# A change to a kernel

A Trainium2 kernel in raw Bass. Each change is traced through the code before it is run; then its result is given, and at the end why.

## The inputs

The reference program's inputs, by name, type and shape:

~~~text
L0_attn_hidden_states: float32 [2, 1024, 128]
L0_attn_in_proj_w: float32 [512, 128]
L0_attn_conv_w: float32 [256, 4]
L0_attn_conv_b: float32 [256]
L0_attn_out_proj_w: float32 [128, 256]
L0_attn_log_dt: float32 [256]
L0_attn_A_re: float32 [256, 16]
L0_attn_A_im: float32 [256, 16]
L0_attn_C_re: float32 [256, 16]
L0_attn_C_im: float32 [256, 16]
L0_attn_D_skip: float32 [256]
L0_ffn_wqkv: float32 [2, 128, 1536]
L0_ffn_q_scale: float32 [2, 64]
L0_ffn_k_scale: float32 [2, 64]
L0_ffn_wo: float32 [2, 512, 128]
L0_ffn_ln_g: float32 [2, 128]
L0_ffn_ln_b: float32 [2, 128]
L0_ffn_w1: float32 [2, 128, 682]
L0_ffn_b1: float32 [2, 682]
L0_ffn_w2: float32 [2, 341, 128]
L0_ffn_b2: float32 [2, 128]
~~~

## The kernel

This version passes the check below. Parts that the changes do not touch are left out, as marked.

~~~python
from contextlib import ExitStack
import numpy as np
import concourse.bass as bass
from concourse import mybir
F32 = mybir.dt.float32
BF16 = mybir.dt.bfloat16
ALU = mybir.AluOpType
ACT = mybir.ActivationFunctionType
AX = mybir.AxisListType
P = 128
B, N = 2, 1024
T = B * N
TILES = T // P
SEQ_TILES = N // P
CHUNK = 512
CHUNKS = T // CHUNK
D = 128
H, DH = 8, 64
INNER = H * DH
WIN = 64
DEPTH = 2
HID = D * 4 * 2 // 3
HB = [(f, min(P, HID - f)) for f in range(0, HID, P)]
EPS = 1e-5
MASKED = -1e38
C_ID, C_CEN, C_ONE, C_FLAG, C_W = 0, P, 2 * P, 3 * P, 3 * P + TILES
NPAR = 10
INITS = 8
DIN, NS = 2 * D, 16
GC = P // NS
GR = DIN // GC
TV = list(range(16)) + [16 * a for a in range(8)] + [16 * a + 1 for a in range(8)] + [P]
NTV = len(TV)
SEL = 2 * P - GC
TRING = 2
ARENA = 37920
MIX_LOADS = 8
PI_A = 6.28125
PI_B = float(np.float32(np.round((2 * np.pi - PI_A) * 2 ** 20) / 2 ** 20))
PI_C = float(np.float32(2 * np.pi - PI_A - PI_B))
PI_IN = 3.1415925
MAGIC = 1.5 * 2 ** 23
T_BANKS = 2
def bc(ap, shape):
    return ap.to_broadcast(list(shape))
def build(nc, ins, kpad, out):
    with ExitStack() as ctx:
        def sb(name, shape, dt=F32):
            return ctx.enter_context(nc.sbuf_tensor(name, shape, dt))
        def sem(name):
            return ctx.enter_context(nc.semaphore(name))
# ... lines 52 to 59 left out
        x_main = sb("x_main", [P, T])
        xa = sb("xa", [P, 1 + T])
# ... lines 62 to 79 left out
            def take(*shape):
                nonlocal at
                n = int(np.prod(shape))
                ap = arena[:, at:at + n]
                at += n
                assert at <= ARENA, at
                names = "abcde"[:len(shape)]
                if len(shape) > 1:
                    ap = ap.rearrange(f"p ({' '.join(names)}) -> p {' '.join(names)}",
                                      **{k: v_ for k, v_ in zip(names, shape)})
                return ap
            return take
        common = 2 * CHUNK + CHUNK
        ln = (par[:, 0:1], par[:, 1:2])
# ... lines 94 to 96 left out
        rot_a = take(DEPTH, TILES, 2, DH)
        rot_b = take(DEPTH, TILES, 2, DH)
        raw_c = take(SEQ_TILES, 2, DH)
        raw_s = take(SEQ_TILES, 2, DH)
        qks = take(DEPTH, 2, DH)
# ... lines 102 to 130 left out
        yz = rbd.rearrange("p a b c d e -> p (a b c d e)").rearrange("p (a b) -> p a b", a=4)
        ipw = take(2 * DIN)
        opw = take(2, D)
        sel = take(SEL)
        tv = take(NTV)
# ... lines 136 to 145 left out
        bank = [ctx.enter_context(nc.psum_tensor(f"bank{i}", [P, CHUNK], F32)) for i in range(8)]
        QK = [bank[0], bank[1]]
        SC = [bank[2], bank[3]]
        TB = [bank[4], bank[5]]
        OB = [bank[6], bank[7]]
        WO = bank[7][:, 384:512]
        s_const = sem("s_const")
        s_mask = sem("s_mask")
        s_raw = sem("s_raw")
        s_x = sem("s_x")
        s_wa = sem("s_wa")
        s_wf = sem("s_wf")
        s_rot = sem("s_rot")
        s_init = sem("s_init")
        s_hs = sem("s_hs")
        s_qk = sem("s_qk")
        s_sq = sem("s_sq")
        s_t12 = sem("s_t12")
        s_ss = sem("s_ss")
# ... lines 165 to 182 left out
        s_sqf = sem("s_sqf")
# ... lines 184 to 194 left out
        s_xa = sem("s_xa")
        s_mac = sem("s_mac")
# ... lines 197 to 225 left out
        s_op = sem("s_op")
        s_mix = sem("s_mix")
        s_out = sem("s_out")
        K_SLOT = {(0, 0): 0, (1, 0): 1, (1, 1): 2, (0, 1): 3}
        def xa_count(layers, m):
            return (layers + 2 * m + 1) * CHUNKS
        def t_before(s):
            if isinstance(s, int):
                return sum(len(t_names(r)) for r in range(s))
            return t_before(4) + 6 * (s - 4)
        def t_base(lx):
            return lx * (6 * TILES)
        def steps(eng, step):
            for s in range(4):
                step(s, s % 2)
            with eng.Fori(0, (TILES - 4) // 2) as i:
                step(2 * i + 4, 0)
                step(2 * i + 5, 1)
            for s in range(TILES, TILES + 4):
                step(s, s % 2)
        def past(s, lag):
            return not isinstance(s, int) or s >= lag
        def live(s, lag):
            return not isinstance(s, int) or 0 <= s - lag < TILES
        def t_names(s):
            lags = (("oT", 4), ("qT", 2), ("kT", 2), ("pT0", 3), ("pT1", 3), ("v", 1))
            return [n for n, lag in lags if live(s, lag)]
        def t_uses(s):
            even = t_before(s if isinstance(s, int) else 4) % 2
            return {n: (t_before(s) + j, (even + j) % 2) for j, n in enumerate(t_names(s))}
        def norm_banks(c, ways):
            return (bank[0], bank[1]) if ways == 1 else (bank[c % 2], bank[2 + c % 2])
        def norm_shift(dve, n, n_plain, c, src, ready):
            k = (n - n_plain) * CHUNKS + c
            if c > 1:
                dve.wait_ge(s_cen, n * CHUNKS + c - 1)
            first = int(c % (N // CHUNK) == 0)
            at = c * CHUNK + 1
            dve.wait_ge(*ready)
            dve.tensor_copy(hsh[0:64, c % 2, :], src[0:64, at:at + CHUNK])
            if first:
                dve.memset(hsh[64:128, c % 2, 0:1], 0.0)
            dve.tensor_copy(hsh[64:128, c % 2, first:CHUNK],
                            src[64:128, at - 1 + first:at - 1 + CHUNK]).then_inc(s_hsh, 1)
        def norm_center(pe, n, c, ways, rhs, ready):
            pe.wait_ge(*ready)
            if c >= ways:
                pe.wait_ge(s_csb, n * CHUNKS + c + 1 - ways)
            pe.matmul(norm_banks(c, ways)[0][:, :], center, rhs, start=True, stop=True).then_inc(s_cen, 1)
        def norm_square(act, n, c, ways, dst, off):
            k = n * CHUNKS + c
            src = norm_banks(c, ways)[0]
            act.wait_ge(s_cen, k + 1)
            if c > 1:
                act.wait_ge(s_var, k - 1)
            act.activation(sqf[:, c % 2, :], src[:, :], ACT.Square).then_inc(s_sqf, 1)
            act.activation(dst[:, off + c * CHUNK:off + (c + 1) * CHUNK], src[:, :], ACT.Copy).then_inc(s_csb, 1)
        def norm_var(pe, n, c, ways):
            k = n * CHUNKS + c
            pe.wait_ge(s_sqf, k + 1)
            if c >= ways:
                pe.wait_ge(s_yn, k + 1 - ways)
            for j in range(4):
                last = pe.matmul(norm_banks(c, ways)[1][:, j:j + 1], sqf[:, c % 2, j * P:(j + 1) * P],
                                 ones[:, 0:1], start=True, stop=True, skip_group_check=True)
            last.then_inc(s_var, 1)
        def norm_vare(dve, n, c, ways):
            dve.wait_ge(s_var, n * CHUNKS + c + 1)
            dve.tensor_scalar(vare[:, 4 * c:4 * c + 4], norm_banks(c, ways)[1][:, 0:4], 1.0 / D, EPS,
                              ALU.mult, ALU.add).then_inc(s_vare, 1)
        def norm_pow(pool, n, c):
            pool.wait_ge(s_vare, n * CHUNKS + c + 1)
            pool.tensor_tensor(rstd[:, 4 * c:4 * c + 4], vare[:, 4 * c:4 * c + 4], exp_half[:, 0:4],
                               ALU.pow).then_inc(s_rstd, 1)
        def norm_diag(dve, n, c):
            k = n * CHUNKS + c
            dve.wait_ge(s_rstd, k + 1)
            if c:
                dve.wait_ge(s_rb, k)
            dve.tensor_tensor(diag[:, :, :], bc(ident.unsqueeze(1), (P, 4, P)),
                              bc(rstd[:, 4 * c:4 * c + 4].unsqueeze(2), (P, 4, P)), ALU.mult).then_inc(s_diag, 1)
        def norm_spread(pe, n, c, ways):
            pe.wait_ge(s_diag, n * CHUNKS + c + 1)
            pe.matmul(norm_banks(c, ways)[1][:, :], ones, diag[:, :, :].rearrange("p a b -> p (a b)"),
                      start=True, stop=True).then_inc(s_rb, 1)
        def norm_scale(dve, n, c, ways, dst, off, gb):
            k = n * CHUNKS + c
            dve.wait_ge(s_rb, k + 1)
            dve.wait_ge(s_csb, k + 1)
            d = dst[:, off + c * CHUNK:off + (c + 1) * CHUNK]
            dve.tensor_tensor(d, d, norm_banks(c, ways)[1][:, :], ALU.mult).then_inc(s_yn, 1)
            dve.wait_ge(s_yn, k + 1)
            if gb is not None:
                dve.tensor_scalar(d, d, gb[0], gb[1], ALU.mult, ALU.add).then_inc(s_y, 1)
            else:
                dve.sem_inc(s_y, 1)
                dve.sem_inc(s_xa, 1)
        def norm_pe(pe, n, src, ready):
            for k in range(CHUNKS + 2):
                if k < CHUNKS:
                    norm_center(pe, n, k, 2, src[:, k * CHUNK:(k + 1) * CHUNK], ready(k))
                if 1 <= k <= CHUNKS:
                    norm_var(pe, n, k - 1, 2)
                if k >= 2:
                    norm_spread(pe, n, k - 2, 2)
        def norm_act(act, n, dst, off):
            for c in range(CHUNKS):
                norm_square(act, n, c, 2, dst, off)
        def norm_pool(pool, n):
            for c in range(CHUNKS):
                norm_pow(pool, n, c)
        def norm_dve(dve, n, dst, off, gb):
            for k in range(CHUNKS + 1):
                if k < CHUNKS:
                    norm_vare(dve, n, k, 2)
                if k:
                    norm_diag(dve, n, k - 1)
                    norm_scale(dve, n, k - 1, 2, dst, off, gb)
        def tail_chunk(s):
            return s - TILES if isinstance(s, int) and TILES <= s < TILES + CHUNKS - 1 else None
        def attention_pe(pe, lx, n):
            pe.wait_ge(s_wa, (lx + 1) * 32)
            base, tb = lx * TILES, t_base(lx)
            def done(s, lag):
                return base + s - lag + 1
            def take(uses, name):
                n, b = uses[name]
                if not isinstance(n, int) or n >= T_BANKS:
                    pe.wait_ge(s_Tf, tb + n - 1)
                return TB[b]
            def step(s, p):
                uses = t_uses(s)
                c = tail_chunk(s)
                if c is not None:
                    if c == 0:
                        pe.wait_ge(s_sq, base + TILES)
# ... lines 362 to 385 left out
                    last.then_inc(s_T, 1)
                def prob_t(r):
                    bk = take(uses, f"pT{r}")
                    for j in range(4):
                        last = pe.transpose(bk[:, j * P:(j + 1) * P], prob[:, r, j, :], ident)
                    last.then_inc(s_T, 1)
                if live(s, 3):
                    pe.wait_ge(s_exp, done(s, 3))
                    prob_t(0)
                if live(s, 4):
                    pe.wait_ge(s_Tf, tb + uses["oT"][0] + 1)
                    for j in range(4):
                        last = pe.matmul(WO, wo[:, j, :], oT[:, j, :], start=(j == 0), stop=(j == 3),
                                         skip_group_check=True)
                    last.then_inc(s_wo, 1)
                if live(s, 3):
                    prob_t(1)
                if c is not None:
                    norm_var(pe, n, c, 1)
                if live(s, 2):
# ... lines 406 to 408 left out
                    for r in range(2):
                        pe.matmul(SC[r][:, :], ident_bf[:, :],
                                  bc(masks[:, bass.ds(s - 2, 1), :], (P, 4, P)),
                                  start=True, stop=False, skip_group_check=True)
                    for hb in range(4):
                        for w in range(2):
                            ka = K_SLOT[(p, 0)]
                            kb = K_SLOT[(p, 1)] if w else K_SLOT[(1 - p, 1)]
                            for r in range(2):
                                last = pe.matmul(
                                    SC[r][WIN * w:WIN * (w + 1), hb * P:(hb + 1) * P],
                                    qT[DH * r:DH * (r + 1), hb, WIN * w:WIN * (w + 1)],
                                    kT[DH * r:DH * (r + 1), hb, ka:kb + 1:kb - ka, :],
                                    start=False, stop=True, skip_group_check=True)
                    last.then_inc(s_sc, 1)
# ... lines 424 to 431 left out
                        pe.wait_ge(s_on, done(s, 4))
                        pe.wait_ge(s_res, done(s, 4))
                    q = 1 - p
                    for h in range(H):
                        for w, vv in ((0, vmix[q]), (1, v[q])):
                            last = pe.matmul(OB[h // 4][WIN * w:WIN * (w + 1), (h % 4) * 65:(h % 4 + 1) * 65],
                                             pT[:, h % 2, h // 2, WIN * w:WIN * (w + 1)], vv[:, h, :],
                                             start=True, stop=True, skip_group_check=True)
                    last.then_inc(s_pv, 1)
                if c is not None:
                    norm_spread(pe, n, c, 1)
            steps(pe, step)
        def attention_act(act, lx, n):
            base, tb = lx * TILES, t_base(lx)
            def done(s, lag):
                return base + s - lag + 1
            def empty(uses, name, dst, pattern, **sizes):
                n, b = uses[name]
                act.wait_ge(s_T, tb + n + 1)
                act.activation(dst, TB[b][:, :].rearrange(pattern, **sizes), ACT.Copy).then_inc(s_Tf, 1)
            def step(s, p):
                uses = t_uses(s)
                if live(s, 4):
                    empty(uses, "oT", oT, "p (j c) -> p j c", j=4)
                if tail_chunk(s) is not None:
                    norm_square(act, n, tail_chunk(s), 1, y, 0)
                if live(s, 2):
                    empty(uses, "qT", qT, "p (j c) -> p j c", j=4)
                    a, c = K_SLOT[(p, 0)], K_SLOT[(p, 1)]
                    empty(uses, "kT", kT[:, :, a:c + 1:c - a, :], "p (j h c) -> p j h c", j=4, h=2)
                if live(s, 3):
                    for r in range(2):
                        empty(uses, f"pT{r}", pT[:, r, :, :], "p (j c) -> p j c", j=4)
                if live(s, 0):
                    if past(s, 2):
                        act.wait_ge(s_ss, done(s, 2))
                    for j in range(2):
                        act.wait_ge(s_t12, 2 * (base + s) + j + 1)
                        last = act.activation(sq[p][:, j * INNER:(j + 1) * INNER], QK[j][:, :], ACT.Square)
                    last.then_inc(s_sq, 1)
                if live(s, 2):
                    act.wait_ge(s_mx, done(s, 2))
                    for r in range(2):
                        for j in range(4):
                            last = act.activation(prob[:, r, j, :], SC[r][:, j * P:(j + 1) * P], ACT.Exp,
                                                  bias=mx[:, 4 * r + j:4 * r + j + 1])
                    last.then_inc(s_exp, 1)
                if live(s, 1):
                    if past(s, 3):
                        act.wait_ge(s_pv, done(s, 3))
                    if past(s, 2):
                        act.wait_ge(s_vm, done(s, 2))
                    empty(uses, "v", v[1 - p][:, :, 0:DH], "p (h c) -> p h c", h=H)
            steps(act, step)
        def attention_dve(dve, lx, l, n):
            base, tb = lx * TILES, t_base(lx)
            def done(s, lag):
                return base + s - lag + 1
            def stage(s, p):
                if past(s, 2):
                    dve.wait_ge(s_T, tb + t_before(s))
                dve.tensor_tensor(hs[p][64:128, 0:1], xa[64:128, bass.ds(s * P, 1)],
                                  flag[64:128, bass.ds(s, 1)], ALU.mult)
                dve.tensor_copy(hs[p][0:64, :], xa[0:64, bass.ds(s * P + 1, P)])
                dve.tensor_copy(hs[p][64:128, 1:P], xa[64:128, bass.ds(s * P + 1, P - 1)]).then_inc(s_hs, 1)
            def shift(c):
                norm_shift(dve, n, n - lx, c, xb, (s_res, base + (c + 1) * (CHUNK // P)))
            def step(s, p):
# ... lines 500 to 520 left out
                if live(s, 1):
                    dve.wait_ge(s_sq, done(s, 1))
                    dve.tensor_reduce(ssum[:, :], sq[1 - p].rearrange("p (h d) -> p h d", d=DH), AX.X,
                                      ALU.add).then_inc(s_ss, 1)
                if live(s, 0):
                    if past(s, 2):
                        dve.wait_ge(s_qkn, done(s, 2))
                    row = l * TILES + s
                    ta = rot_a.rearrange("p l t a d -> p (l t) a d")[:, bass.ds(row, 1), :, :]
                    tbb = rot_b.rearrange("p l t a d -> p (l t) a d")[:, bass.ds(row, 1), :, :]
                    for j in range(2):
                        dve.wait_ge(s_qk, 2 * (base + s) + j + 1)
                        src = QK[j][:, :].rearrange("p (h d) -> p h d", h=H)
                        o1 = t1[p][:, j * INNER:(j + 1) * INNER].rearrange("p (h d) -> p h d", h=H)
                        o2 = t2[p][:, j * INNER:(j + 1) * INNER].rearrange("p (h d) -> p h d", h=H)
                        dve.tensor_tensor(o1, src, bc(ta[:, :, j, :], (P, H, DH)), ALU.mult)
                        dve.tensor_tensor(o2[:, :, 0:32], src[:, :, 32:64], bc(tbb[:, :, j, 0:32], (P, H, 32)),
                                          ALU.mult)
                        dve.tensor_tensor(o2[:, :, 32:64], src[:, :, 0:32], bc(tbb[:, :, j, 32:64], (P, H, 32)),
                                          ALU.mult).then_inc(s_t12, 1)
                        if j == 0 and live(s, 1):
                            clip(s)
                elif live(s, 1):
                    clip(s)
                if c is not None:
                    norm_vare(dve, n, c, 1)
                if live(s, 4):
                    dve.wait_ge(s_wo, done(s, 4))
                    t = s - 4
                    dve.tensor_tensor(xb[:, bass.ds(t * P + 1, P)], xa[:, bass.ds(t * P + 1, P)], WO,
                                      ALU.add).then_inc(s_res, 1)
                if live(s, 2):
                    dve.wait_ge(s_sc, done(s, 2))
                    if past(s, 3):
                        dve.wait_ge(s_exp, done(s, 3))
                    for r in range(2):
                        last = dve.tensor_reduce(mx[:, 4 * r:4 * r + 4], SC[r][:, :].rearrange("p (h d) -> p h d", d=P),
                                                 AX.X, ALU.max, negate=True)
                    last.then_inc(s_mx, 1)
                if c is not None:
                    if c < CHUNKS - 2:
                        shift(c + 1)
                    norm_diag(dve, n, c)
                    norm_scale(dve, n, c, 1, y, 0, ln)
                if isinstance(s, int) and s == TILES + 3:
                    shift(CHUNKS - 1)
            def clip(s):
                dve.wait_ge(s_ss, done(s, 1))
                if past(s, 2):
                    dve.wait_ge(s_rn, done(s, 2))
                dve.tensor_scalar(smax[:, :], ssum[:, :], 1e-24, None, ALU.max).then_inc(s_ssm, 1)
            steps(dve, step)
        def attention_pool(pool, lx, n):
            base, tb = lx * TILES, t_base(lx)
            def done(s, lag):
                return base + s - lag + 1
            def step(s, p):
                if live(s, 1):
# ... lines 579 to 584 left out
                    if live(s, 2):
                        pool.wait_ge(s_T, tb + t_uses(s)["kT"][0] + 1)
                    pool.tensor_tensor(qkn.rearrange("p (h d) -> p h d", d=DH),
                                       t1[1 - p].rearrange("p (h d) -> p h d", d=DH),
                                       bc(rn[:, :].unsqueeze(2), (P, 2 * H, DH)), ALU.mult).then_inc(s_qkn, 1)
                if live(s, 0):
                    pool.wait_ge(s_t12, 2 * done(s, 0))
                    pool.tensor_tensor(t1[p], t1[p], t2[p], ALU.add).then_inc(s_add, 1)
                if tail_chunk(s) is not None:
                    norm_pow(pool, n, tail_chunk(s))
            steps(pool, step)
        FB = len(HB)
        LAST = CHUNKS - 1
        def up(u):
            return bank[2 + 2 * (u % 2)], bank[3 + 2 * (u % 2)]
        def ffn_pe(pe, lx, n, m):
            pe.wait_ge(s_wf, (lx + 1) * (16 * (FB + 2)))
            pe.wait_ge(s_exp, (lx + 1) * TILES)
            pe.wait_ge(s_Tf, t_base(lx + 1))
# ... lines 604 to 606 left out
            def down(u):
                c, f = divmod(u, FB)
                _, w = HB[f]
                if f == 0:
                    if c > 1:
                        pe.wait_ge(s_xa, xa_count(lx, m) + c - 1)
                pe.wait_ge(s_hid, kb + u + 1)
                last = pe.matmul(bank[6 + c % 2][:, :], w2[0:w, f, :], hid[0:w, u % 2, :],
                                 start=(f == 0), stop=(f == FB - 1))
                last.then_inc(s_down, 1)
# ... lines 617 to 634 left out
        def ffn_act(act, lx, n):
            kb = lx * (CHUNKS * FB)
            norm_square(act, n, LAST, 1, y, 0)
            for u in range(CHUNKS * FB):
                c, f = divmod(u, FB)
                _, w = HB[f]
                act.wait_ge(s_ag, kb + u + 1)
                if u > 1:
                    act.wait_ge(s_hid, kb + u - 1)
                act.activation(gel[0:w, u % 2, :], up(u)[1][0:w, :], ACT.Gelu,
                               bias=par[0:w, 7 + f:8 + f]).then_inc(s_gel, 1)
        def ffn_dve(dve, lx, n):
            kb = lx * (CHUNKS * FB)
            norm_vare(dve, n, LAST, 1)
            def finish(c):
                dve.wait_ge(s_down, kb + (c + 1) * FB)
                sl = slice(1 + c * CHUNK, 1 + (c + 1) * CHUNK)
                dve.scalar_tensor_tensor(out=xa[:, sl], in0=bank[6 + c % 2][:, :], scalar=par[:, 2:3],
                                         in1=xb[:, sl], op0=ALU.add, op1=ALU.add).then_inc(s_xa, 1)
            for u in range(CHUNKS * FB):
                c, f = divmod(u, FB)
                _, w = HB[f]
                dve.wait_ge(s_gel, kb + u + 1)
                if u > 1:
                    dve.wait_ge(s_down, kb + u - 1)
                dve.scalar_tensor_tensor(out=hid[0:w, u % 2, :], in0=up(u)[0][0:w, :],
                                         scalar=par[0:w, 4 + f:5 + f], in1=gel[0:w, u % 2, :],
                                         op0=ALU.add, op1=ALU.mult).then_inc(s_hid, 1)
                if u == 0:
                    norm_diag(dve, n, LAST)
                if u == 1:
                    norm_scale(dve, n, LAST, 1, y, 0, ln)
                if f == 0 and c:
                    finish(c - 1)
            finish(CHUNKS - 1)
        def layer_norm_index(m, l):
            return 4 * m + 1 + l
        def outer(m):
            return 4 * m
        def main_ready(m):
            return lambda c: (s_x, 16) if m == 0 else (s_mix, CHUNKS)
        def masks_dve(dve):
            dve.tensor_copy(ident_bf[:, :], ident)
            for t in range(0, TILES, SEQ_TILES):
                dve.tensor_copy(masks[:, t, :], raw_m[:, 0, :])
                last = dve.tensor_copy(masks[:, t + 1:t + SEQ_TILES, :], bc(raw_m[:, 1:2, :], (P, SEQ_TILES - 1, P)))
            last.then_inc(s_mask, 1)
        def rotary_dve(dve, m):
            dve.wait_ge(s_raw, 48 * (m + 1))
            for l in range(DEPTH):
                for half in range(B):
                    t = slice(half * SEQ_TILES, (half + 1) * SEQ_TILES)
                    for tab, raw, to, fro in ((rot_a, raw_c, slice(0, DH), slice(0, DH)),
                                              (rot_b, raw_s, slice(0, 32), slice(32, 64)),
                                              (rot_b, raw_s, slice(32, 64), slice(0, 32))):
                        last = dve.tensor_tensor(tab[:, l, t, :, to], raw[:, :, :, to],
                                                 bc(qks[:, l, :, fro].unsqueeze(1), (P, SEQ_TILES, 2, to.stop - to.start)),
                                                 ALU.mult)
            last.then_inc(s_rot, 1)
            dve.wait_ge(s_rot, m + 1)
        def macaron_pe(pe, m):
            norm_pe(pe, outer(m), x_main, main_ready(m))
            with pe.Fori(0, DEPTH) as l:
                lx = l + DEPTH * m
                attention_pe(pe, lx, layer_norm_index(m, l))
                ffn_pe(pe, lx, layer_norm_index(m, l), m)
        def macaron_act(act, m):
            norm_act(act, outer(m), xa, 1)
            with act.Fori(0, DEPTH) as l:
                lx = l + DEPTH * m
                attention_act(act, lx, layer_norm_index(m, l))
                ffn_act(act, lx, layer_norm_index(m, l))
        def macaron_dve(dve, m):
            rotary_dve(dve, m)
            norm_dve(dve, outer(m), xa, 1, None)
            with dve.Fori(0, DEPTH) as l:
                lx = l + DEPTH * m
                dve.wait_ge(s_y, layer_norm_index(m, l) * CHUNKS)
                dve.wait_ge(s_wf, (lx + 1) * (16 * (FB + 2)))
                attention_dve(dve, lx, l, layer_norm_index(m, l))
                ffn_dve(dve, lx, layer_norm_index(m, l))
            dve.wait_ge(s_xa, xa_count(DEPTH * (m + 1), m))
            dve.scalar_tensor_tensor(out=x_main[:, :], in0=xa[:, 1:1 + T], scalar=0.5, in1=x_main[:, :],
                                     op0=ALU.mult, op1=ALU.add).then_inc(s_mac, 1)
        def macaron_pool(pool, m):
            norm_pool(pool, outer(m))
            with pool.Fori(0, DEPTH) as l:
                lx = l + DEPTH * m
                pool.wait_ge(s_y, layer_norm_index(m, l) * CHUNKS)
                pool.wait_ge(s_xa, xa_count(lx, m))
                attention_pool(pool, lx, layer_norm_index(m, l))
                norm_pow(pool, layer_norm_index(m, l), LAST)
        NMIX = outer(0) + 3
        def mixer_pe(pe):
            pe.wait_ge(s_mc, 16 * MIX_LOADS)
            pe.wait_ge(s_g, 1)
            pe.wait_ge(s_mac, 1)
            for g in range(GR):
                q, half = g % (P // GC), g // (P // GC)
                last = pe.matmul(bank[7][:, half * P:(half + 1) * P], sel[:, P - GC - GC * q:2 * P - GC - GC * q],
                                 g_t[:, 0, g, :], start=(q == 0), stop=(q == P // GC - 1), skip_group_check=True)
            last.then_inc(s_kk, 1)
            for c in range(2):
                pe.wait_ge(s_row, c + 1)
                row = pre[1].rearrange("p (g t) -> p g t", g=GR)
                for k in range(GR // 4):
                    n = c * (GR // 4) + k
                    if n > 1:
                        pe.wait_ge(s_ve, n - 1)
                    for j in range(4):
                        last = pe.transpose(bank[n % 2][:, j * P:(j + 1) * P], row[:, 4 * k + j, :], ident)
                    last.then_inc(s_vt, 1)
            pe.wait_ge(s_ve, 2 * (GR // 4))
            norm_pe(pe, NMIX, x_main, lambda c: (s_mac, 1))
            pe.wait_ge(s_ipk, 1)
            u = 0
            for e in range(4):
                for c in range(CHUNKS):
                    if e == 0:
                        pe.wait_ge(s_y, NMIX * CHUNKS + CHUNKS)
                        pe.wait_ge(s_csb, (NMIX + 1) * CHUNKS)
                    if u > 1:
                        pe.wait_ge(s_silu, u - 1)
                    bk = bank[u % 2]
                    at = 1 + c * CHUNK
                    if e < 2:
                        for k in range(4):
                            cut = k if c % 2 == 0 else 0
                            last = pe.matmul(bk[:, cut:CHUNK], ipk[:, 3 - k, e * P:(e + 1) * P],
                                             xa[:, at + cut - k:at + CHUNK - k], start=(k == 0), stop=(k == 3),
                                             skip_group_check=True)
                    else:
                        last = pe.matmul(bk[:, :], ipw[:, e * P:(e + 1) * P], xa[:, at:at + CHUNK],
                                         start=True, stop=True)
                    last.then_inc(s_in, 1)
# ... lines 770 to 791 left out
            for q in range(GR // 4):
# ... lines 793 to 795 left out
                for j in range(4):
                    g = 4 * q + j
                    pe.wait_ge(s_toep[g % TRING], 16 * (g // TRING + 1))
                    for c in range(2):
                        pe.matmul(bank[6 + q % 2][:, j * P:(j + 1) * P], g_t[:, c, g, :],
                                  rbd[:, q % 2, c, j, :, :].rearrange("p h t -> p (h t)"),
                                  start=(c == 0), stop=False, skip_group_check=True)
                    for hh in range(GC):
                        last = pe.matmul(bank[6 + q % 2][:, j * P + hh * TILES:j * P + (hh + 1) * TILES],
                                         toep[:, g % TRING, hh, :], x_tok[:, g * GC + hh, :],
                                         start=False, stop=True, skip_group_check=True)
                    last.then_inc(s_yg, 1)
            pe.wait_ge(s_ye, GR // 4)
            def project(c):
                pe.wait_ge(s_yz, 2 * c + 2)
                if c > 1:
                    pe.wait_ge(s_mix, c - 1)
                for blk in range(2):
                    last = pe.matmul(bank[2 + c % 2][:, :], opw[:, blk, :], yz[:, 2 * (c % 2) + blk, :],
                                     start=(blk == 0), stop=(blk == 1))
                last.then_inc(s_op, 1)
            for c in range(CHUNKS):
                for blk in range(2):
                    n = 2 * c + blk
                    if n > 1:
                        pe.wait_ge(s_yz, n - 1)
                    for j in range(4):
                        last = pe.transpose(bank[n % 2][:, j * P:(j + 1) * P],
                                            ysb[:, blk * P:(blk + 1) * P, 4 * c + j], ident)
                    last.then_inc(s_yt, 1)
                if c:
                    project(c - 1)
            project(CHUNKS - 1)
        def mixer_act(act):
# ... lines 830 to 854 left out
            for n in range(2 * CHUNKS):
                blk, c = divmod(n, CHUNKS)
                act.wait_ge(s_xt, n + 1)
                act.activation(x_tok[:, blk * P:(blk + 1) * P, 4 * c:4 * c + 4].rearrange("p h t -> p t h"),
                               bank[2 + n % 2][:, :].rearrange("p (t h) -> p t h", t=4), ACT.Copy).then_inc(s_xe, 1)
            for q in range(GR // 4):
                act.wait_ge(s_yg, 4 * q + 4)
                act.activation(ysb[:, 4 * q * GC:4 * (q + 1) * GC, :].rearrange("p h t -> p (h t)"),
                               bank[6 + q % 2][:, :], ACT.Copy).then_inc(s_ye, 1)
        def mixer_dve(dve):
            linked = [0]
            def link(ins):
                linked[0] += 1
                ins.then_inc(s_link, 1)
                dve.wait_ge(s_link, linked[0])
            dve.wait_ge(s_mc, 16 * MIX_LOADS)
# ... lines 871 to 873 left out
            a_re, a_im, c_re, c_im = (prm[:, i, :] for i in range(1, 5))
            dve.tensor_tensor(ipk, cw, bc(ipw[:, 0:DIN].unsqueeze(1), (P, 4, DIN)), ALU.mult).then_inc(s_ipk, 1)
            dve.wait_ge(s_dt, 1)
            dve.tensor_tensor(ar, dt, a_re, ALU.mult)
# ... lines 878 to 881 left out
            tvb = bc(tv.unsqueeze(1), (P, GR, NTV))
            dve.tensor_tensor(gt(pre[0][:, 0:n_t]), bc(ar.unsqueeze(2), (P, GR, NTV)), tvb, ALU.mult).then_inc(s_tr, 1)
            link(dve.tensor_tensor(gt(ph), bc(ai.unsqueeze(2), (P, GR, NTV)), tvb, ALU.mult))
            for c, quarter in ((1, 0.0), (0, 0.25)):
# ... lines 886 to 958 left out
            link(dve.tensor_copy(kp[:, :, P - 1:2 * P - 1], bank[7][:, 0:2 * P].rearrange("p (a t) -> p a t", a=2)))
            tt(kp[:, :, P - 1:P], kp[:, :, P - 1:P], chp[:, 2:4].unsqueeze(2), ALU.add).then_inc(s_kp, 1)
            norm_dve(dve, NMIX, xa, 1, None)
            dve.wait_ge(s_kd, 16)
            for n in range(2 * (GR // 4)):
# ... lines 964 to 968 left out
                tt(t4, bank[4 + n % 2][:, :].rearrange("p (g h t) -> p g h t", g=4, h=GC),
                   bc(blockd.unsqueeze(1).unsqueeze(3), (P, 4, GC, TILES)), ALU.mult).then_inc(s_um, 1)
                dve.wait_ge(s_um, n + 1)
                dve.tensor_reduce(ust[:, c, 4 * q:4 * q + 4, :], t4.rearrange("p g h t -> p g t h"), AX.X,
                                  ALU.add).then_inc(s_ur, 1)
            dve.wait_ge(s_ur, 2 * (GR // 4))
            u5 = ust.rearrange("p c g (b j) -> p c g b j", b=B)
# ... lines 976 to 978 left out
            pb = tmp[:, 1, 0:2 * GR * B].rearrange("p (c g b) -> p c g b", c=2, g=GR)
            for j in range(1, SEQ_TILES):
                tt(pa, u5[:, :, :, :, j - 1], wr, ALU.mult)
                tt(pb[:, 0], u5[:, 1, :, :, j - 1], wi, ALU.mult)
                link(tt(pb[:, 1], u5[:, 0, :, :, j - 1], wi, ALU.mult))
                link(tt(u5[:, :, :, :, j], u5[:, :, :, :, j], pa, ALU.add))
                tt(u5[:, 0, :, :, j], u5[:, 0, :, :, j], pb[:, 0], ALU.subtract)
                link(tt(u5[:, 1, :, :, j], u5[:, 1, :, :, j], pb[:, 1], ALU.add))
            s6 = sh.rearrange("p c g (b j) -> p (c g) b j", b=B)
            dve.memset(s6[:, :, :, 0:1], 0.0)
            link(dve.tensor_copy(s6[:, :, :, 1:SEQ_TILES],
                                 ust.rearrange("p c g (b j) -> p (c g) b j", b=B)[:, :, :, 0:SEQ_TILES - 1]))
            for q in range(GR // 4):
                if q > 1:
                    dve.wait_ge(s_yg, 4 * (q - 1))
                for c in range(2):
                    tt(rbd[:, q % 2, c], bc(sh[:, c, 4 * q:4 * q + 4, :].unsqueeze(2), (P, 4, GC, TILES)),
                       bc(blockd.unsqueeze(1).unsqueeze(3), (P, 4, GC, TILES)), ALU.mult).then_inc(s_r, 1)
            def residual(c):
                dve.wait_ge(s_op, c + 1)
                xm = x_main[:, c * CHUNK:(c + 1) * CHUNK]
                tt(xm, xm, bank[2 + c % 2][:, :], ALU.add).then_inc(s_mix, 1)
            for n in range(2 * CHUNKS):
                c, blk = divmod(n, 2)
                dve.wait_ge(s_yt, n + 1)
                if blk == 0 and c > 1:
                    dve.wait_ge(s_op, c - 1)
                tt(yz[:, 2 * (c % 2) + blk, :], bank[n % 2][:, :], zs[blk][:, c * CHUNK:(c + 1) * CHUNK],
                   ALU.mult).then_inc(s_yz, 1)
                if blk and c:
                    residual(c - 1)
            residual(CHUNKS - 1)
        def mixer_pool(pool):
            norm_pool(pool, NMIX)
        def mixer_sync(sp):
            sp.wait_ge(s_mac, 1)
            for dst, name in ((prm, "prm"), (tv, "tv"), (blockd, "blockd"), (sel, "sel"), (ipw, "ipw"), (opw, "opw"),
                              (cw, "cw"), (chp, "chp")):
                sp.dma_start(dst, ins[name]).then_inc(s_mc, 16)
            sp.wait_ge(s_kp, 1)
            sp.dma_start(kpad.rearrange("(a p) t -> p a t", p=P), kp).then_inc(s_kd, 16)
            sp.wait_ge(s_kd, 16)
            for g in range(GR):
                if g >= TRING:
                    sp.wait_ge(s_yg, g - TRING + 1)
                src = bass.AP(tensor=kpad.tensor, offset=kpad.offset + g * GC * 2 * P, ap=[[1, P], [2 * P, GC], [1, P]])
                sp.dma_start(toep[:, g % TRING, :, :], src).then_inc(s_toep[g % TRING], 16)
        block = ctx.enter_context(nc.Block())
        @block.sync
        def _(sp):
            sp.dma_start(consts[:, :], ins["consts"]).then_inc(s_const, 16)
            sp.dma_start(x_main[:, :], ins["x"]).then_inc(s_x, 16)
            sp.dma_start(raw_m, ins["masks"]).then_inc(s_const, 16)
            def rotary_loads():
                sp.dma_start(raw_c, ins["rot_c"]).then_inc(s_raw, 16)
                sp.dma_start(raw_s, ins["rot_s"]).then_inc(s_raw, 16)
                sp.dma_start(qks, ins["qks"]).then_inc(s_raw, 16)
            rotary_loads()
            for lx in range(2 * DEPTH):
                l = lx % DEPTH
                if lx:
                    sp.wait_ge(s_wo, lx * TILES)
                sp.dma_start(wqkv[:, :], ins["wqkv"][l]).then_inc(s_wa, 16)
                sp.dma_start(wo[:, :, :], ins["wo"][l].rearrange("(j p) n -> p j n", p=P)).then_inc(s_wa, 16)
                if lx:
                    sp.wait_ge(s_xa, xa_count(lx, (lx - 1) // DEPTH))
                sp.dma_start(w1[:, :], ins["w1"][l]).then_inc(s_wf, 16)
                for f, (at, w) in enumerate(HB):
                    sp.dma_start(w2[0:w, f, :], ins["w2"][l][at:at + w, :]).then_inc(s_wf, 16)
                sp.dma_start(par[:, :], ins["par"][l]).then_inc(s_wf, 16)
                if lx == DEPTH:
                    mixer_sync(sp)
                    sp.wait_ge(s_mix, CHUNKS)
                    rotary_loads()
            sp.wait_ge(s_mac, 2)
            sp.dma_start(out, x_main[:, :]).then_inc(s_out, 16)
            sp.wait_ge(s_out, 16)
        @block.gpsimd
        def _(pool):
            pool.memset(exp_half[:, :], -0.5).then_inc(s_init, 1)
            pool.memset(xa[:, 0:1], 0.0).then_inc(s_init, 1)
            pool.memset(xb[:, 0:1], 0.0).then_inc(s_init, 1)
            pool.memset(kT[:, :, :, :], 0.0).then_inc(s_init, 1)
            for i in range(2):
                pool.memset(v[i][:, :, :], 1.0).then_inc(s_init, 1)
                pool.memset(vmix[i][:, :, :], 0.0).then_inc(s_init, 1)
            pool.wait_ge(s_init, INITS)
            pool.wait_ge(s_const, 32)
            macaron_pool(pool, 0)
            mixer_pool(pool)
            macaron_pool(pool, 1)
        @block.scalar
        def _(act):
            act.wait_ge(s_init, INITS)
            macaron_act(act, 0)
            mixer_act(act)
            macaron_act(act, 1)
        @block.vector
        def _(dve):
            dve.wait_ge(s_const, 32)
            masks_dve(dve)
            dve.wait_ge(s_init, INITS)
            macaron_dve(dve, 0)
            mixer_dve(dve)
            macaron_dve(dve, 1)
        @block.tensor
        def _(pe):
            pe.wait_ge(s_const, 32)
            pe.wait_ge(s_mask, 1)
            macaron_pe(pe, 0)
            mixer_pe(pe)
            macaron_pe(pe, 1)
def shape_constants():
# ... lines 1092 to 1106 left out
    half = np.arange(0, DH, 2, dtype=np.float32)
# ... lines 1108 to 1114 left out
    c = np.stack([np.tile(cos * sc, 2) * qk_scale, np.tile(cos / sc, 2)], 1)
# ... lines 1116 to 1122 left out
def kernel(**inputs):
# ... lines 1124 to 1151 left out
    for name, arr in arrays.items():
        arr = np.ascontiguousarray(arr)
        feeds["in_" + name] = arr
        aps[name] = nc.dram_tensor("in_" + name, arr.shape, mybir.dt.from_np(arr.dtype), kind="ExternalInput").ap()
    out = nc.dram_tensor("out_x", (P, T), F32, kind="ExternalOutput").ap()
    kpad = nc.dram_tensor("kpad", (DIN, 2 * P), F32, kind="Internal").ap()
# ... lines 1158 to 1161 left out
~~~

## The check

Each version is built for the chip and then run in the instruction-level simulator with its race detector on. The run must end, and the outputs must be finite and agree with the reference within bounds. A version can fail by a data race, a semaphore race, a deadlock, NaN or inf, wrong values, a read of memory that it has not written, or a refusal by the build. The simulator fills memory that was never written with NaN and refuses most reads of bytes that still belong to an earlier tile.

## Change 1, to the kernel above

~~~diff
--- before.py
+++ after.py
@@ -152,7 +152,7 @@
         s_const = sem("s_const")
         s_mask = sem("s_mask")
         s_raw = sem("s_raw")
-        s_x = sem("s_x")
+        s_x = [sem(f"s_x{c}") for c in range(CHUNKS)]
         s_wa = sem("s_wa")
         s_wf = sem("s_wf")
         s_rot = sem("s_rot")
@@ -334,15 +334,17 @@
         def norm_pool(pool, n):
             for c in range(CHUNKS):
                 norm_pow(pool, n, c)
-        def norm_dve(dve, n, dst, off, gb):
+        def norm_dve(dve, n, dst, off, gb, beside=None):
             for k in range(CHUNKS + 1):
                 if k < CHUNKS:
                     norm_vare(dve, n, k, 2)
+                    if beside is not None:
+                        beside(k)
                 if k:
                     norm_diag(dve, n, k - 1)
                     norm_scale(dve, n, k - 1, 2, dst, off, gb)
-        def tail_chunk(s):
-            return s - TILES if isinstance(s, int) and TILES <= s < TILES + CHUNKS - 1 else None
+        def tail_chunk(s, lag=0):
+            return s - lag - TILES if isinstance(s, int) and 0 <= s - lag - TILES < CHUNKS - 1 else None
         def attention_pe(pe, lx, n):
             pe.wait_ge(s_wa, (lx + 1) * 32)
             base, tb = lx * TILES, t_base(lx)
@@ -392,6 +394,8 @@
                 if live(s, 3):
                     pe.wait_ge(s_exp, done(s, 3))
                     prob_t(0)
+                if tail_chunk(s, 1) is not None:
+                    norm_spread(pe, n, tail_chunk(s, 1), 1)
                 if live(s, 4):
                     pe.wait_ge(s_Tf, tb + uses["oT"][0] + 1)
                     for j in range(4):
@@ -438,8 +442,6 @@
                                              pT[:, h % 2, h // 2, WIN * w:WIN * (w + 1)], vv[:, h, :],
                                              start=True, stop=True, skip_group_check=True)
                     last.then_inc(s_pv, 1)
-                if c is not None:
-                    norm_spread(pe, n, c, 1)
             steps(pe, step)
         def attention_act(act, lx, n):
             base, tb = lx * TILES, t_base(lx)
@@ -542,6 +544,11 @@
                             clip(s)
                 elif live(s, 1):
                     clip(s)
+                if tail_chunk(s, 1) is not None:
+                    norm_diag(dve, n, tail_chunk(s, 1))
+                    if tail_chunk(s, 1) == 0:
+                        dve.wait_ge(s_wf, (lx + 1) * (16 * (FB + 2)))
+                    norm_scale(dve, n, tail_chunk(s, 1), 1, y, 0, ln)
                 if c is not None:
                     norm_vare(dve, n, c, 1)
                 if live(s, 4):
@@ -560,8 +567,6 @@
                 if c is not None:
                     if c < CHUNKS - 2:
                         shift(c + 1)
-                    norm_diag(dve, n, c)
-                    norm_scale(dve, n, c, 1, y, 0, ln)
                 if isinstance(s, int) and s == TILES + 3:
                     shift(CHUNKS - 1)
             def clip(s):
@@ -672,26 +677,24 @@
         def outer(m):
             return 4 * m
         def main_ready(m):
-            return lambda c: (s_x, 16) if m == 0 else (s_mix, CHUNKS)
+            return lambda c: (s_x[c], 16) if m == 0 else (s_mix, c + 1)
         def masks_dve(dve):
             dve.tensor_copy(ident_bf[:, :], ident)
             for t in range(0, TILES, SEQ_TILES):
                 dve.tensor_copy(masks[:, t, :], raw_m[:, 0, :])
                 last = dve.tensor_copy(masks[:, t + 1:t + SEQ_TILES, :], bc(raw_m[:, 1:2, :], (P, SEQ_TILES - 1, P)))
             last.then_inc(s_mask, 1)
-        def rotary_dve(dve, m):
+        def rotary_dve(dve, m, part):
             dve.wait_ge(s_raw, 48 * (m + 1))
-            for l in range(DEPTH):
-                for half in range(B):
-                    t = slice(half * SEQ_TILES, (half + 1) * SEQ_TILES)
-                    for tab, raw, to, fro in ((rot_a, raw_c, slice(0, DH), slice(0, DH)),
-                                              (rot_b, raw_s, slice(0, 32), slice(32, 64)),
-                                              (rot_b, raw_s, slice(32, 64), slice(0, 32))):
-                        last = dve.tensor_tensor(tab[:, l, t, :, to], raw[:, :, :, to],
-                                                 bc(qks[:, l, :, fro].unsqueeze(1), (P, SEQ_TILES, 2, to.stop - to.start)),
-                                                 ALU.mult)
+            l, half = divmod(part, B)
+            t = slice(half * SEQ_TILES, (half + 1) * SEQ_TILES)
+            for tab, raw, to, fro in ((rot_a, raw_c, slice(0, DH), slice(0, DH)),
+                                      (rot_b, raw_s, slice(0, 32), slice(32, 64)),
+                                      (rot_b, raw_s, slice(32, 64), slice(0, 32))):
+                last = dve.tensor_tensor(tab[:, l, t, :, to], raw[:, :, :, to],
+                                         bc(qks[:, l, :, fro].unsqueeze(1), (P, SEQ_TILES, 2, to.stop - to.start)),
+                                         ALU.mult)
             last.then_inc(s_rot, 1)
-            dve.wait_ge(s_rot, m + 1)
         def macaron_pe(pe, m):
             norm_pe(pe, outer(m), x_main, main_ready(m))
             with pe.Fori(0, DEPTH) as l:
@@ -705,17 +708,18 @@
                 attention_act(act, lx, layer_norm_index(m, l))
                 ffn_act(act, lx, layer_norm_index(m, l))
         def macaron_dve(dve, m):
-            rotary_dve(dve, m)
-            norm_dve(dve, outer(m), xa, 1, None)
+            norm_dve(dve, outer(m), xa, 1, None, lambda part: rotary_dve(dve, m, part))
+            dve.wait_ge(s_rot, CHUNKS * (m + 1))
             with dve.Fori(0, DEPTH) as l:
                 lx = l + DEPTH * m
                 dve.wait_ge(s_y, layer_norm_index(m, l) * CHUNKS)
-                dve.wait_ge(s_wf, (lx + 1) * (16 * (FB + 2)))
                 attention_dve(dve, lx, l, layer_norm_index(m, l))
                 ffn_dve(dve, lx, layer_norm_index(m, l))
-            dve.wait_ge(s_xa, xa_count(DEPTH * (m + 1), m))
-            dve.scalar_tensor_tensor(out=x_main[:, :], in0=xa[:, 1:1 + T], scalar=0.5, in1=x_main[:, :],
-                                     op0=ALU.mult, op1=ALU.add).then_inc(s_mac, 1)
+            for c in range(CHUNKS):
+                dve.wait_ge(s_xa, xa_count(DEPTH * (m + 1) - 1, m) + c + 1)
+                xm = x_main[:, c * CHUNK:(c + 1) * CHUNK]
+                dve.scalar_tensor_tensor(out=xm, in0=xa[:, 1 + c * CHUNK:1 + (c + 1) * CHUNK], scalar=0.5, in1=xm,
+                                         op0=ALU.mult, op1=ALU.add).then_inc(s_mac, 1)
         def macaron_pool(pool, m):
             norm_pool(pool, outer(m))
             with pool.Fori(0, DEPTH) as l:
@@ -728,7 +732,7 @@
         def mixer_pe(pe):
             pe.wait_ge(s_mc, 16 * MIX_LOADS)
             pe.wait_ge(s_g, 1)
-            pe.wait_ge(s_mac, 1)
+            pe.wait_ge(s_mac, CHUNKS)
             for g in range(GR):
                 q, half = g % (P // GC), g // (P // GC)
                 last = pe.matmul(bank[7][:, half * P:(half + 1) * P], sel[:, P - GC - GC * q:2 * P - GC - GC * q],
@@ -745,7 +749,7 @@
                         last = pe.transpose(bank[n % 2][:, j * P:(j + 1) * P], row[:, 4 * k + j, :], ident)
                     last.then_inc(s_vt, 1)
             pe.wait_ge(s_ve, 2 * (GR // 4))
-            norm_pe(pe, NMIX, x_main, lambda c: (s_mac, 1))
+            norm_pe(pe, NMIX, x_main, lambda c: (s_mac, CHUNKS))
             pe.wait_ge(s_ipk, 1)
             u = 0
             for e in range(4):
@@ -811,7 +815,7 @@
                 if c > 1:
                     pe.wait_ge(s_mix, c - 1)
                 for blk in range(2):
-                    last = pe.matmul(bank[2 + c % 2][:, :], opw[:, blk, :], yz[:, 2 * (c % 2) + blk, :],
+                    last = pe.matmul(bank[4 + c % 2][:, :], opw[:, blk, :], yz[:, 2 * (c % 2) + blk, :],
                                      start=(blk == 0), stop=(blk == 1))
                 last.then_inc(s_op, 1)
             for c in range(CHUNKS):
@@ -997,7 +1001,7 @@
             def residual(c):
                 dve.wait_ge(s_op, c + 1)
                 xm = x_main[:, c * CHUNK:(c + 1) * CHUNK]
-                tt(xm, xm, bank[2 + c % 2][:, :], ALU.add).then_inc(s_mix, 1)
+                tt(xm, xm, bank[4 + c % 2][:, :], ALU.add).then_inc(s_mix, 1)
             for n in range(2 * CHUNKS):
                 c, blk = divmod(n, 2)
                 dve.wait_ge(s_yt, n + 1)
@@ -1011,7 +1015,7 @@
         def mixer_pool(pool):
             norm_pool(pool, NMIX)
         def mixer_sync(sp):
-            sp.wait_ge(s_mac, 1)
+            sp.wait_ge(s_mac, CHUNKS)
             for dst, name in ((prm, "prm"), (tv, "tv"), (blockd, "blockd"), (sel, "sel"), (ipw, "ipw"), (opw, "opw"),
                               (cw, "cw"), (chp, "chp")):
                 sp.dma_start(dst, ins[name]).then_inc(s_mc, 16)
@@ -1027,7 +1031,9 @@
         @block.sync
         def _(sp):
             sp.dma_start(consts[:, :], ins["consts"]).then_inc(s_const, 16)
-            sp.dma_start(x_main[:, :], ins["x"]).then_inc(s_x, 16)
+            for c in range(CHUNKS):
+                sp.dma_start(x_main[:, c * CHUNK:(c + 1) * CHUNK],
+                             ins["x"][:, c * CHUNK:(c + 1) * CHUNK]).then_inc(s_x[c], 16)
             sp.dma_start(raw_m, ins["masks"]).then_inc(s_const, 16)
             def rotary_loads():
                 sp.dma_start(raw_c, ins["rot_c"]).then_inc(s_raw, 16)
@@ -1050,9 +1056,10 @@
                     mixer_sync(sp)
                     sp.wait_ge(s_mix, CHUNKS)
                     rotary_loads()
-            sp.wait_ge(s_mac, 2)
-            sp.dma_start(out, x_main[:, :]).then_inc(s_out, 16)
-            sp.wait_ge(s_out, 16)
+            for c in range(CHUNKS):
+                sp.wait_ge(s_mac, CHUNKS + c + 1)
+                sp.dma_start(out[:, c * CHUNK:(c + 1) * CHUNK], x_main[:, c * CHUNK:(c + 1) * CHUNK]).then_inc(s_out, 16)
+            sp.wait_ge(s_out, 16 * CHUNKS)
         @block.gpsimd
         def _(pool):
             pool.memset(exp_half[:, :], -0.5).then_inc(s_init, 1)
~~~

### Trace

1. The hunks in order.
- `s_x` becomes four semaphores.
- `norm_dve` gains `beside`; `tail_chunk` gains `lag`.
- `attention_pe`: `norm_spread` (bank[1], `s_rb`) moves from the end of step s to step s+1, after `prob_t(0)`.
- `attention_dve`: `norm_diag` and `norm_scale` move likewise, with an `s_wf` wait before the first scale.
- `main_ready`: per-chunk `s_x[c]` or `s_mix` c+1.
- `rotary_dve` is split into four parts, and `s_rot` counts four per macaron.
- `macaron_dve` drops the early `s_wf` wait and writes `x_main` in four chunks, so `s_mac` counts four.
- The `s_mac` waits become CHUNKS.
- `project` and `residual` move from banks 2/3 to 4/5.
- The input and output DMAs are chunked.

2. Input. Each `s_x[c]` receives exactly one DMA with 16, and `norm_pe` calls `ready(k)` for k=0..3, so center k reads columns 512k..512k+511 after their own DMA. No two DMAs share a count here. Later, DVE reads `x_main` after chains through those PE matmuls.

3. Rotary. `divmod(part, B)` for part 0,1,2,3 gives (0,0),(0,1),(1,0),(1,1): both layers and both halves. `beside(k)` runs only for k<4. `s_rot` reaches 4, then 8, matching `CHUNKS * (m + 1)`. In macaron 1 the first part waits for `s_raw` 96, whose loads are issued after `s_mix` 4. By then PE has finished `project(3)`, so the mixer buffers printed as possible arena neighbours (`opw`, `yz`) have been consumed. Can this wait block the loads? DVE incremented `s_mix` before entering macaron 1, so no.

4. Tail indices, TILES=16. `tail_chunk(s)` is 0,1,2 at s=16,17,18; with lag 1 it is 0,1,2 at s=17,18,19. `steps` ends at 19, so all three chunks are spread and scaled; LAST=3 remains in the FFN code. In the loop s is not an int and both forms give None.

5. Could the moved tail work close a wait cycle?
- Step 16: PE `norm_var(0)` feeds DVE `norm_vare(0)`, which feeds pool `norm_pow(0)`.
- Step 17: DVE `norm_diag(0)` waits for `s_rstd`, already reachable from step 16. PE `norm_spread(0)` waits for that diag. Before it, `prob_t(0)` waits for the exp of tile 14, made by ACT in step 16. A center of chunk 1 needs `shift(1)`, which DVE runs in step 16, and `s_csb` from ACT in step 16.
- DVE scale(0) then raises `s_yn`; PE `norm_var(1)`, later in step 17, needs it; DVE `norm_vare(1)` follows scale(0).
The order is consistent.

6. Step 18 repeats this with chunk 1: `norm_diag(1)` waits for `s_rb` of chunk 0, and `shift(2)` was run in DVE step 17. In step 19 PE spreads chunk 2 before the output projection, while DVE scales chunk 2 before waiting for `s_wo`. `shift(3)` waits for `s_res` base+16, raised by the residual for t=15 earlier in step 19. It also needs `s_cen` of chunk 1, long done. The exact placement of center and the oT work in PE, and of attention normalisation in DVE, is partly left out; the printed DVE part after the insertion contains only vare, residual, max and shift, none of which feeds PE before its spread.

7. Bank hazards in the tail. `norm_banks(c,1)` is bank[0], bank[1]. Spread(c) overwrites the variance columns only after diag(c), which follows vare(c) on DVE and the pool result. `norm_var(c+1)` waits for `s_yn` of c, so PE does not write bank[1] while DVE reads it. Center(c+1) waits for `s_csb`, closing ACT reads of bank[0]. Chunk 0 first waits for `s_sq` base+16; ACT squares only after `s_t12`, so DVE reads of QK are also finished.

8. Dropped `s_wf` wait. Printed attention DVE code uses `par` only through `ln` in `norm_scale`; the first scale at s=17 is preceded by the wait for (lx+1)*16*(FB+2). FFN uses come later. The weight loads depend on the previous layer's `s_xa`, not on the present attention, so waiting mid-tail cannot starve them. `FB` is a closure name assigned before the call. Lines 500 to 520 are left out and cannot be judged.

9. `s_xa` counts. Macaron 0: norm 4, layer 0 gives 8, layer 1 gives 12. The new waits are xa_count(1,0)+c+1 = 9..12. Mixer norm gives 16, macaron 1 norm 20, layers 24 and 28; xa_count(3,1)=24, waits 25..28. These match, and each chunk is read at 1+512c.

10. `s_mac`: 4 after macaron 0, 8 after macaron 1. Mixer PE and sync wait for 4; output chunk c waits for 5+c. One engine makes all increments in order. `s_out` is waited only at its total of 64, so mixed DMA completions do not matter. `mixer_act` lines 830 to 854 are left out; whether they name `s_mac` is not visible.

11. Early start of macaron 1. PE reaches center(0) only after `project(3)`, which waited for `s_yz` 8, so DVE has read banks 0 and 1 for n=6 and 7. Center k waits for `s_mix` k+1, so residual(k) has written its slice; residual(k+1) touches other columns. Var and spread use banks 2/3 while residual(2) and residual(3) may still read 4/5. The Trainium skill's PSUM page makes simultaneous access by two engines to one bank and quadrant an error; moving the projection keeps the banks separate.

12. Are banks 4/5 free at `project(0)`? Their DVE readers are the `t4` multiplies, followed on DVE by waits on `s_um` and `s_ur`, before the `s_yz` values PE awaits. Reuse by project(c), c>1, waits for `s_mix` c-1. Bank 2's ACT readers (`x_tok`) precede the `s_ye` increments that PE awaited.

13. ACT now writes `xa` and `sqf` for macaron 1 while residual(1..3) may run. The `xa` readers are earlier PE matmuls and DVE's mixer norm, both ordered before the new `s_cen`. Yz and residual read `zs`, `x_main` and PSUM. `common = 2 * CHUNK + CHUNK` matches sqf (2*512) plus diag (4*128), suggesting a region kept by both layouts, though the takes are left out. `rstd` and `vare` follow DVE's order.

14. Forecast: no fault is found. The riskiest new access is the macaron 1 norm writing banks 0 to 3 while the mixer tail is still adding; `pe.wait_ge(s_yz, 2 * c + 2)` at c=3 and the `bank[4 + c % 2]` move close it. The tail cycle is closed by pool's step-16 power. Remaining doubt sits in the lines left out. The version is expected to pass.

Verdict before the run: it passes the check (chance of passing: 85 in 100).

### Result

The version passed the check.

## Why change 1 passed

A near version failed with a data race:

~~~text
PsumBankConflict: PSUM bank conflict (core 0): PE WRITE(bank2) and the earlier DVE READ(bank2) both use PSUM bank 2, partitions 0-31, and nothing orders them: the earlier instruction is DVE instruction #936 and engine PE is only synchronized with DVE instructions through #935.
Prior Instruction I-2776 : DVE TensorTensor wait:S[s_op]>=3 out=[dt.float32@x_main_set+1024:[[2048, 128], [1, 512]]] in=[dt.float32@x_main_set+1024:[[2048, 128], [1, 512]], dt.float32@bank2_set:[[512, 128], [1, 512]]] op=AluOpType.add  update:S[s_mix]++1
[cut]
~~~

From that version to this one:

~~~diff
--- before.py
+++ after.py
@@ -816,5 +816,5 @@
                     pe.wait_ge(s_mix, c - 1)
                 for blk in range(2):
-                    last = pe.matmul(bank[2 + c % 2][:, :], opw[:, blk, :], yz[:, 2 * (c % 2) + blk, :],
+                    last = pe.matmul(bank[4 + c % 2][:, :], opw[:, blk, :], yz[:, 2 * (c % 2) + blk, :],
                                      start=(blk == 0), stop=(blk == 1))
                 last.then_inc(s_op, 1)
@@ -1002,5 +1002,5 @@
                 dve.wait_ge(s_op, c + 1)
                 xm = x_main[:, c * CHUNK:(c + 1) * CHUNK]
-                tt(xm, xm, bank[2 + c % 2][:, :], ALU.add).then_inc(s_mix, 1)
+                tt(xm, xm, bank[4 + c % 2][:, :], ALU.add).then_inc(s_mix, 1)
             for n in range(2 * CHUNKS):
                 c, blk = divmod(n, 2)
~~~

The weakest place is the relaxed wait `(s_mix, c + 1)` in `main_ready`. Before macaron 1, PE has waited for `s_yz` 8 in `project(3)`. DVE issues `residual(2)` only after that eighth `yz` multiply, and `residual(3)` after it. PE then needs `s_mix` 1 for center 0 and `s_mix` 2 for center 1. `norm_var` of chunk 0 follows at k=1 and writes `bank[2 + c % 2]`, bank 2. Nothing there waits for the third `s_mix` increment.

In the near version `residual(2)` read `bank[2 + c % 2]`, also bank 2. The message names it: `wait:S[s_op]>=3`, `x_main_set+1024`, `bank2_set`, DVE #936, with PE synchronized only through #935, likely the eighth `yz` multiply. The PE write is likely `norm_var` of chunk 0; the message cuts its instruction. The old wait for `(s_mix, CHUNKS)` had protected the same banks.

Here `project` and `residual` use `bank[4 + c % 2]`, so the late adds read banks 4 and 5 while the norm uses 0 to 3. Chunk k of `x_main` stays covered by `s_mix` k+1. The deciding rule, one bank touched by two engines with nothing ordering them, comes from the message. The Trainium skill's PSUM page says such accesses at the same time, in one bank and quadrant, raise a hardware error on the chip; neither version's chip behaviour was run.

The trace in hindsight. The forecast was right. Step 11 decided it, with step 12 for banks 4 and 5 being free.

Step 11 is false in "Var and spread use banks 2/3 while residual(2) and residual(3) may still read 4/5", as to spread: `norm_spread` waits for `s_diag`, and DVE issues that `norm_diag` after both residuals. Only `norm_var` can overlap them.

Step 13 is false in "while residual(1..3) may run": center 0 follows `project(3)`, which waits for `s_mix` 2, so only `residual(2)` and `residual(3)` remain.

Steps 6, 8, 10 and 13 leaned partly on left-out lines. The pass settles in the simulator the doubts about hidden `s_mac` and `par` uses, the tail's wait order and the arena overlap.

To carry over. When a wait for all chunks becomes a wait per chunk, check not only the data slice it guards but also every PSUM bank that the later work writes while the remaining chunks are still being read, and name the wait or the bank choice that separates them.
